# Start-up reordering: split load of the first image, weight loads on the ScalarE queue, earlier value projection for image 1

A Trainium2 kernel in raw Bass, reviewed for correctness before it was run.

## The reference

~~~python
import numpy as np
import jax
import jax.numpy as jnp
def _softmax(x, axis=-1):
    return jax.nn.softmax(x, axis=axis)
def _gelu(x):
    return jax.nn.gelu(x, approximate=True)
def _silu(x):
    return jax.nn.silu(x)
def _sigmoid(x):
    return jax.nn.sigmoid(x)
def _layernorm(x, axis=-1, eps=1e-05):
    m = jnp.mean(x, axis=axis, keepdims=True)
    v = jnp.var(x, axis=axis, keepdims=True)
    return (x - m) / jnp.sqrt(v + eps)
def _scatter_add(tgt, idx, src, axis=0):
    return tgt.at[idx].add(src)
def _segment_sum(src, seg, n):
    return jax.ops.segment_sum(src, seg, n)
kernel_name = 'mk_conv_attn_hybrid_d2_conv_nchw128_r2_78ef41'
def setup_inputs(seed: int=0):
    np.random.seed(seed)
    _w = jnp.asarray
    def _rec_inputs():
        import jax
        import jax.numpy as jnp
        _gk = jax.random.key(seed)
        x = -0.0005207 + 1.001 * jax.random.normal(jax.random.fold_in(_gk, 1), (4, 64, 32, 32), jnp.float32)
        return x
    x = _rec_inputs()
    def _L0_conv_setup():
        import jax, jax.numpy as jnp
        import numpy as np
        B, C, H, W = (4, 64, 32, 32)
        MEDIA_C = 32
        key = jax.random.key(seed)
        ks = jax.random.split(key, 5)
        return {'x': jax.random.normal(ks[0], (B, C, H, W), dtype=jnp.float32), 'wq': jax.random.normal(ks[1], (MEDIA_C, C), dtype=jnp.float32) * (1.0 / np.sqrt(C)), 'wk': jax.random.normal(ks[2], (MEDIA_C, C), dtype=jnp.float32) * (1.0 / np.sqrt(C)), 'wv': jax.random.normal(ks[3], (MEDIA_C, C), dtype=jnp.float32) * (1.0 / np.sqrt(C)), 'wo': jax.random.normal(ks[4], (C, MEDIA_C), dtype=jnp.float32) * (1.0 / np.sqrt(MEDIA_C))}
    _L0_conv_all = _L0_conv_setup()
    _L0_conv_in = {k: v for k, v in _L0_conv_all.items() if k in ('wq', 'wk', 'wv', 'wo')}
    del _L0_conv_all
    def _L1_attn_setup():
        import jax, jax.numpy as jnp
        import numpy as np
        key = jax.random.key(seed)
        inputs = jax.random.normal(key, (4, 2048, 64), dtype=jnp.float32)
        return {'inputs': inputs}
    _L1_attn_all = _L1_attn_setup()
    _L1_attn_in = {k: v for k, v in _L1_attn_all.items() if k in ()}
    del _L1_attn_all
    def _L1_ffn_setup():
        import jax, jax.numpy as jnp
        import numpy as np
        B, N, D, C, E, K = (8, 4096, 64, 64, 8, 2)
        key = jax.random.key(seed)
        k0, k1, k2 = jax.random.split(key, 3)
        x = jax.random.normal(k0, (B, N, D), dtype=jnp.float32)
        router_w = jax.random.normal(k1, (D, E), dtype=jnp.float32) * 0.05
        router_b = jnp.zeros((E,), dtype=jnp.float32)
        expert_w = jax.random.normal(k2, (E, D, C), dtype=jnp.float32) * (1.0 / np.sqrt(D))
        expert_b = jnp.zeros((E, C), dtype=jnp.float32)
        return {'x': x, 'router_w': router_w, 'router_b': router_b, 'expert_w': expert_w, 'expert_b': expert_b}
    _L1_ffn_all = _L1_ffn_setup()
    _L1_ffn_in = {k: v for k, v in _L1_ffn_all.items() if k in ('router_w', 'router_b', 'expert_w', 'expert_b')}
    del _L1_ffn_all
    return {'x': x, 'L0_conv_wq': _L0_conv_in['wq'], 'L0_conv_wk': _L0_conv_in['wk'], 'L0_conv_wv': _L0_conv_in['wv'], 'L0_conv_wo': _L0_conv_in['wo'], 'L1_ffn_router_w': _L1_ffn_in['router_w'], 'L1_ffn_router_b': _L1_ffn_in['router_b'], 'L1_ffn_expert_w': _L1_ffn_in['expert_w'], 'L1_ffn_expert_b': _L1_ffn_in['expert_b']}
def reference(x, L0_conv_wq, L0_conv_wk, L0_conv_wv, L0_conv_wo, L1_ffn_router_w, L1_ffn_router_b, L1_ffn_expert_w, L1_ffn_expert_b):
    import jax
    import jax.numpy as jnp
    def _L0_conv_ref(x, wq, wk, wv, wo):
        import jax, jax.numpy as jnp
        import numpy as np
        B, C, H, W = (4, 64, 32, 32)
        MEDIA_C = 32
        b, c, h, w = x.shape
        n = h * w
        xf = x.reshape(b, c, n)
        q = jnp.einsum('mc,bcn->bmn', wq, xf)
        k = jnp.einsum('mc,bcn->bmn', wk, xf)
        v = jnp.einsum('mc,bcn->bmn', wv, xf)
        att = jnp.einsum('bmi,bmj->bij', k, q)
        att = jax.nn.softmax(att, axis=2)
        agg = jnp.einsum('bij,bmj->bmi', att, v)
        out = x + jnp.einsum('cm,bmn->bcn', wo, agg).reshape(b, c, h, w)
        return out
    def _L1_attn_ref(inputs):
        import jax, jax.numpy as jnp
        import numpy as np
        scores = jnp.einsum('bqd,bkd->bqk', inputs, inputs)
        weights = jax.nn.softmax(scores, axis=-1)
        out = jnp.einsum('bqk,bkd->bqd', weights, inputs)
        return out
    def _L1_ffn_ref(x, router_w, router_b, expert_w, expert_b):
        import jax, jax.numpy as jnp
        import numpy as np
        B, N, D, C, E, K = (8, 4096, 64, 64, 8, 2)
        router_probs = jax.nn.softmax(x @ router_w + router_b, axis=-1)
        top_p, top_i = jax.lax.top_k(router_probs, K)
        top_p = top_p / jnp.sum(top_p, axis=-1, keepdims=True)
        expert_out = jnp.einsum('bnd,edc->bnec', x, expert_w) + expert_b
        gathered = jnp.take_along_axis(expert_out, top_i[..., None], axis=2)
        return jnp.einsum('bnk,bnkc->bnc', top_p, gathered)
    def _gn(v, G=32, eps=1e-05):
        B_, C_, H_, W_ = v.shape
        g = v.reshape(B_, G, C_ // G, H_, W_)
        m = jnp.mean(g, axis=(2, 3, 4), keepdims=True)
        s = jnp.var(g, axis=(2, 3, 4), keepdims=True)
        return ((g - m) / jnp.sqrt(s + eps)).reshape(v.shape)
    def _ln_c(v, eps=1e-06):
        m = jnp.mean(v, axis=1, keepdims=True)
        s = jnp.var(v, axis=1, keepdims=True)
        return (v - m) / jnp.sqrt(s + eps)
    def _ln_t(v, eps=1e-05):
        m = jnp.mean(v, axis=-1, keepdims=True)
        s = jnp.var(v, axis=-1, keepdims=True)
        return (v - m) / jnp.sqrt(s + eps)
    def _to_tokens(v):
        B_, C_, H_, W_ = v.shape
        return v.reshape(B_, C_, H_ * W_).transpose(0, 2, 1)
    def _from_tokens(t, like):
        B_, C_, H_, W_ = like.shape
        return t.transpose(0, 2, 1).reshape(B_, C_, H_, W_)
    x = _L0_conv_ref(x, L0_conv_wq, L0_conv_wk, L0_conv_wv, L0_conv_wo)
    t = _to_tokens(x)
    t = t + _L1_attn_ref(_ln_t(t))
    t = t + _L1_ffn_ref(_ln_t(t), L1_ffn_router_w, L1_ffn_router_b, L1_ffn_expert_w, L1_ffn_expert_b)
    x = _from_tokens(t, x)
    return x
_drawn_inputs = setup_inputs
def setup_inputs(seed=0):
    import zlib
    import numpy as np
    out = dict(_drawn_inputs(seed))
    spreads = {'L1_ffn_router_b': (0.0, 0.1), 'L1_ffn_expert_b': (0.0, 0.274)}
    factors = {}
    for name, (base, spread) in spreads.items():
        noise = np.random.default_rng([zlib.crc32(name.encode()), seed]).standard_normal(out[name].shape)
        drawn = base * np.exp(spread * noise) if base else spread * noise
        out[name] = jnp.asarray(drawn.astype(out[name].dtype))
    for name, factor in factors.items():
        out[name] = (out[name] * factor).astype(out[name].dtype)
    return out
~~~

## The kernel before

This version passed the check below.

Parts that the change does not touch are left out, as marked.

~~~python
from contextlib import ExitStack
import concourse.bass as bass
from concourse import mybir
ALU = mybir.AluOpType
ACT = mybir.ActivationFunctionType
AX = mybir.AxisListType
F32 = mybir.dt.float32
F32R = mybir.dt.float32r
F16 = mybir.dt.float16
P = 128
B, C, N, M, E = 4, 64, 1024, 32, 8
CHUNK = 512
T = N // P
EPS = 1e-5
ONE = M
ROW = 3 * M
ROOT_C = float(C) ** 0.5
SHIFT = float(C) / 2
RING = 3
DEEP = 4
def per_tile(name, b):
    return [(f"{name}{t}", b) for t in range(T)]
HEAD = [("w3", 0), ("q", 0), ("k", 0), ("vx", 0)] + per_tile("mx", 0) + [("q", 1), ("k", 1), ("vx", 1), ("mr", 0)]
FIRST = [("st0", 0), ("st1", 0), ("mx0", 1), ("st2", 0), ("mx1", 1), ("st3", 0), ("mx2", 1), ("mx3", 1), ("st4", 0),
         ("mx4", 1), ("st5", 0), ("mx5", 1), ("st6", 0), ("mx6", 1), ("st7", 0), ("mx7", 1), ("mr", 1), ("po", 0)]
SECOND = [("st0", 1), ("st1", 1), ("st2", 1), ("q", 2), ("st3", 1), ("k", 2), ("st4", 1), ("vx", 2), ("st5", 1),
          ("uT", 0), ("mx0", 2), ("st6", 1), ("mx1", 2), ("st7", 1), ("mx2", 2)]
THIRD = [("s0", 0), ("mx3", 2), ("s1", 0), ("po", 1), ("mx4", 2), ("s2", 0), ("q", 3), ("s3", 0), ("mx5", 2),
         ("k", 3), ("s4", 0), ("mx6", 2), ("s5", 0), ("uT", 1), ("mx7", 2), ("s6", 0), ("vx", 3), ("s7", 0),
         ("mr", 2), ("mx0", 3), ("mx1", 3)]
FOURTH = [("st0", 2), ("st1", 2), ("mx2", 3), ("st2", 2), ("st3", 2), ("mx3", 3), ("st4", 2), ("st5", 2), ("wT", 0),
          ("st6", 2), ("st7", 2), ("rt", 0), ("mx4", 3)]
FIFTH = [("s0", 1), ("s1", 1), ("mx5", 3), ("po", 2), ("s2", 1), ("s3", 1), ("mx6", 3), ("s4", 1), ("e0", 0),
         ("s5", 1), ("uT", 2), ("mx7", 3), ("e1", 0), ("s6", 1), ("e2", 0), ("s7", 1), ("mr", 3), ("e3", 0)]
SIXTH = [("st0", 3), ("st1", 3), ("st2", 3), ("st3", 3), ("yT", 0), ("st4", 3), ("st5", 3), ("wT", 1), ("st6", 3),
         ("st7", 3), ("rt", 1)]
SEVENTH = [("s0", 2), ("s1", 2), ("po", 3), ("s2", 2), ("s3", 2), ("e0", 1), ("s4", 2), ("e1", 1), ("s5", 2),
           ("uT", 3), ("e2", 1), ("s6", 2), ("e3", 1), ("s7", 2)]
EIGHTH = [("s0", 3), ("s1", 3), ("s2", 3), ("s3", 3), ("yT", 1), ("s4", 3), ("s5", 3), ("wT", 2), ("s6", 3),
          ("rt", 2), ("s7", 3), ("e0", 2)]
TAIL = [("e1", 2), ("e2", 2), ("wT", 3), ("e3", 2), ("rt", 3), ("e0", 3), ("e1", 3), ("e2", 3), ("e3", 3)]
ORDER = HEAD + FIRST + SECOND + THIRD + FOURTH + FIFTH + SIXTH + SEVENTH + EIGHTH + TAIL
PLACE = {use: (n % RING, n) for n, use in enumerate(ORDER)}
def chunk(h):
    return slice(h * CHUNK, (h + 1) * CHUNK)
def col(tile):
    return (tile % 2) * CHUNK + (tile // 2) * P
def build(nc, x, wq, wk, wv, wo, rw, rb, ew, eb, out):
    ctx = ExitStack()
    with ctx:
        def sb(name, shape, dt=F32):
            return ctx.enter_context(nc.sbuf_tensor(name, shape, dt))
        def sem(name):
            return ctx.enter_context(nc.semaphore(name))
# ... lines 55 to 62 left out
        ramp = sb("ramp", [P, T, E])
        w3 = sb("w3", [ROW, 2, C])
        wo4 = sb("wo4", [C, 4, M])
        w1 = sb("w1", [P, 2, 3, M], F32R)
        w2 = sb("w2", [P, 2, 3, M], F32R)
        vx1 = sb("vx1", [P, M + C], F32R)
# ... lines 69 to 78 left out
        tile_mask = sb("tile_mask", [T * E, T])
        xin = sb("xin", [P, B, N])
        xst = two("xst", [P, N], F32R)
        qst = two("qst", [P, N], F32R)
# ... lines 83 to 122 left out
        gate_t = sb("gate_t", [T * E, P])
        prod = sb("prod", [P, T // 2, E, 2, C])
        half = sb("half", [P, E // 2, 2, C])
        quart = sb("quart", [P, E // 4, 2, C])
        ysum = sb("ysum", [P, T, C])
        ybias = sb("ybias", [P, T, C])
        yres = sb("yres", [P, T, C])
        y = sb("y", [P, T, C])
        ring = ctx.enter_context(nc.psum_tensor("ring", [P, RING, 2, CHUNK], F32))
        acc1 = ctx.enter_context(nc.psum_tensor("acc1", [P, CHUNK], F32))
        acc2 = ctx.enter_context(nc.psum_tensor("acc2", [P, CHUNK], F32))
        sum2 = [acc2, acc2, acc2, acc1]
        gates_at = [acc1, acc1, acc2, acc2]
        s_fill = sem("ring_filled")
        s_const = sem("const_ready")
        s_filler = sem("filler_ready")
        s_pool = sem("pool_step")
        s_shift = sem("shift_ready")
        s_w3 = sem("w3_loaded")
        s_wol = sem("wo_loaded")
        s_ew = sem("experts_loaded")
        s_x = [sem(f"x_loaded{b}") for b in range(B)]
        s_wr1 = sem("weights_rounded")
        s_wts = sem("weights_split")
        s_woT = sem("wo_turned")
        s_wblk = sem("wo_blk_ready")
        s_er = sem("experts_rounded")
        s_es = sem("experts_split")
        s_xr = sem("x_rounded")
        s_xs = sem("x_split")
        s_qr = sem("q_rounded")
        s_kr = sem("k_rounded")
        s_qk0 = sem("chunk_projected")
        s_qs = sem("q_split")
        s_ks = sem("k_split")
        s_vx = sem("v_and_x_ready")
        s_mx = sem("rowmax_ready")
        s_nm = sem("negmax_split")
        s_mrow = sem("maxrow_ready")
        s_p1 = sem("probs1_ready")
        s_av1 = sem("agg_summed")
        s_agg = sem("agg_ready")
        s_po = sem("projection_read")
# ... lines 166 to 209 left out
        def release(name, b):
            table = {"w3": (s_wts, 3), "q": (s_qs, b + 2), "k": (s_ks, b + 2), "vx": (s_vx, 2 * b + 2),
                     "mr": (s_mrow, 2 * b + 2), "po": (s_po, b + 1), "uT": (s_z, 2 * b + 2),
                     "wT": (s_ws, b + 1), "rt": (s_lg, b + 1), "yT": (s_ob, b + 1)}
            if name in table:
                return table[name]
            family, at = {"mx": s_mx, "st": s_p1, "s": s_p2, "e": s_prod}[name[:-1]], int(name[-1])
            return family, (T // 2 if name[0] == "e" else T) * b + at + 1
        def filled(engine, name, b):
            buf, n = PLACE[(name, b)]
            engine.wait_ge(s_fill, n + 1)
            return ring[:, buf]
        def flat(buf):
            return buf.rearrange("p a n -> p (a n)")
        class Steps:
            def __init__(self, engine, s, per_image, b):
                self.engine, self.s, self.per, self.base, self.n = engine, s, per_image, b * per_image, 0
            def then(self, instruction):
                self.n += 1
                instruction.then_inc(self.s, 1)
                self.engine.wait_ge(self.s, self.base + self.n)
            def end(self):
                assert self.n == self.per, (self.n, self.per)
        block = ctx.enter_context(nc.Block())
        @block.sync
        def _(sp):
            def load_x(b):
                for h in range(2):
                    sp.dma_start(xin[h * C:(h + 1) * C, b, :], x[b].rearrange("c h w -> c (h w)")).then_inc(s_x[b], 16)
            load_x(0)
            for n, w in enumerate((wq, wk, wv)):
                sp.dma_start(w3[n * M:(n + 1) * M, :, :], w.unsqueeze(1).to_broadcast([M, 2, C])).then_inc(s_w3, 16)
            sp.wait_ge(s_const, 1)
            for h in range(2):
                sp.dma_start(wo4[:, 2 * h, :], wo).then_inc(s_wol, 16)
            load_x(1)
            for h in range(2):
                sp.dma_start(e_in[h * C:(h + 1) * C, :, :], ew.rearrange("e d c -> d e c")).then_inc(s_ew, 16)
                sp.dma_start(r_in[h * C:(h + 1) * C, :], rw).then_inc(s_ew, 16)
            sp.dma_start(rb_all[:, :], rb.rearrange("(a e) -> a e", a=1).to_broadcast([P, E])).then_inc(s_ew, 16)
            for t in range(T):
                sp.dma_start(eb_in[t * E:(t + 1) * E, :], eb).then_inc(s_ew, 16)
            for b in range(2, B):
                load_x(b)
            flat_out = out.rearrange("b c h w -> (b c) (h w)")
            for b in range(B - 1):
                sp.wait_ge(s_ob, b + 1)
                for h in range(2):
                    sp.dma_start(flat_out[b * C:(b + 1) * C, chunk(h)], ob[b % 2][h * C:(h + 1) * C, :]).then_inc(s_out[b % 2], 16)
            b = B - 1
            for half_sum in range(2):
                sp.wait_ge(s_ob, B + half_sum)
                lo, hi = half_sum * CHUNK // 2, (half_sum + 1) * CHUNK // 2
                for h in range(2):
                    sp.dma_start(flat_out[b * C:(b + 1) * C, h * CHUNK + lo:h * CHUNK + hi],
                                 ob[b % 2][h * C:(h + 1) * C, lo:hi]).then_inc(s_out[b % 2], 16)
            sp.wait_ge(s_out[0], 2 * 32)
            sp.wait_ge(s_out[1], 3 * 32)
        @block.gpsimd
        def _(pool):
# ... lines 270 to 301 left out
            def split_x(b):
                pool.wait_ge(s_xr, b + 2)
                first = xst[b % 2][C:P, :]
                pool.tensor_tensor(first, xin[C:P, b, :], first.bitcast(F32), ALU.subtract).then_inc(s_xs, 1)
                pool.wait_ge(s_xs, b + 2)
            def sum_pair(b, g):
# ... lines 308 to 341 left out
            for b, pairs in ((2, (1, 2, 3)), (3, (0, 1, 2))):
                for n, g in enumerate(pairs):
                    pool.wait_ge(s_prod, (T // 2) * b + g + 1)
                    pool.tensor_tensor(prod[:, g, 0:E // 2], prod[:, g, 0:E // 2], prod[:, g, E // 2:E],
                                       ALU.add).then_inc(s_half, 1)
        @block.tensor
        def _(pe):
            taken = iter(range(len(ORDER)))
            def take(name, b):
                buf, n = PLACE[(name, b)]
                assert n == next(taken), (name, b)
                if n >= RING:
                    pe.wait_ge(*release(*ORDER[n - RING]))
                return ring[:, buf]
            def project_qk(name, b):
# ... lines 357 to 360 left out
                for h in range(2):
                    if b == 0 and which == 0:
                        pe.wait_ge(s_xs, h + 1)
                    rows = xst[b % 2][:, h * CHUNK:(h + 1) * CHUNK]
                    pe.matmul(buf[0:ROW, h, :], w1[:, which].rearrange("p r m -> p (r m)"), rows, start=True, stop=False)
                    mm = pe.matmul(buf[0:ROW, h, :], w2[:, which].rearrange("p r m -> p (r m)"), rows, start=False, stop=True)
                    if b == 0 and h == 0:
                        mm.then_inc(s_qk0, 1)
                mm.then_inc(s_fill, 1)
            def project_v(b):
                buf = take("vx", b)
                for tile in range(T):
                    toks = xst[b % 2][:, col(tile):col(tile) + P]
                    o = (tile % 4) * (M + C)
                    pe.matmul(buf[:, tile // 4, o:o + M + C], toks, vx1[:, :], start=True, stop=False)
                    mm = pe.matmul(buf[:, tile // 4, o:o + M + C], toks, vx2[:, :], start=False, stop=True)
                mm.then_inc(s_fill, 1)
            def max_scores(b, tile):
                buf = take(f"mx{tile}", b)
                if tile == 0:
# ... lines 381 to 386 left out
                mm.then_inc(s_fill, 1)
            def max_row(b):
                buf = take("mr", b)
                pe.wait_ge(s_nm, 2 * (b + 1))
                for tile in range(T):
                    c = col(tile)
                    mm = pe.matmul(flat(buf)[0:ROW + 2, c:c + P], nmax[:, tile, :], ident_r[:, :], start=True, stop=True)
                mm.then_inc(s_fill, 1)
            def scores1(b, j):
# ... lines 396 to 440 left out
            def u_transposed(b):
# ... lines 442 to 444 left out
                for which in (1, 0):
                    for tile in range(T):
                        c = col(tile)
                        mm = pe.transpose(buf[:, which, :].bitcast(F16)[:, c:c + P],
                                          uhl[:, tile, which:which + 2, :].rearrange("p a c -> p (a c)"), ident_h[:, :])
                    if which:
                        mm.then_inc(s_uT, 1)
# ... lines 452 to 492 left out
            def experts(b, g):
                buf = take(f"e{g}", b)
                products = [(w, e) for w in (w_hi[b % 2], w_lo[b % 2]) for e in (e1, e2)]
                for n, (w, e) in enumerate(products):
                    for h in range(2):
                        rows = slice(h * C, (h + 1) * C)
# ... lines 499 to 508 left out
                pe.wait_ge(s_gt, b + 1)
                pe.matmul(gates_at[b][:, :], gate_t[:, :], eb_blk[:, :, :].rearrange("p t c -> p (t c)"),
                          start=True, stop=True).then_inc(s_gb, 1)
            def start_sums(b, tiles, bank):
                for t in tiles:
                    pe.matmul(bank[:, t % len(tiles) * P:(t % len(tiles) + 1) * P],
                              tok2[b % 2][:, 2 * t:2 * t + 2, :].rearrange("p h c -> p (h c)"), ident[:, :],
                              start=(t == tiles[0]), stop=False)
                for t in tiles:
                    pe.matmul(bank[:, t % len(tiles) * P:(t % len(tiles) + 1) * P],
                              eb_blk[:, 2 * t:2 * t + 2, :].rearrange("p h c -> p (h c)"), gate_t[:, :],
                              start=False, stop=False)
            def add_experts(b, t, n, where, last):
                for e in range(n):
                    mm = pe.matmul(where, prod[:, t, e].rearrange("p h c -> p (h c)"), ident[:, :],
                                   start=False, stop=(last and e == n - 1))
                mm.then_inc(s_sums, 1)
            def keep_clock(n, bank=acc1):
                for _ in range(n):
                    pe.matmul(bank[:, :], filler[:, 0:P], filler[:, :], start=True, stop=True)
            pe.wait_ge(s_filler, 1)
            keep_clock(9)
            buf = take("w3", 0)
            pe.wait_ge(s_const, 2)
            pe.wait_ge(s_w3, 3 * 16)
            pe.transpose(buf[:, 0, 0:ROW], w3[:, :, :].rearrange("p a c -> p (a c)"), ident[0:ROW, 0:ROW]).then_inc(s_fill, 1)
            keep_clock(2)
            pe.wait_ge(s_wts, 3)
            project_qk("q", 0)
            project_qk("k", 0)
            project_v(0)
            for tile in range(T):
                max_scores(0, tile)
                if tile >= RING - 1:
                    keep_clock(2)
            pe.wait_ge(s_wol, 2 * 16)
            pe.transpose(acc2[:, 0:C], wo4[:, :, :].rearrange("p a m -> p (a m)"), ident[0:C, 0:C]).then_inc(s_woT, 1)
            project_qk("q", 1)
            project_qk("k", 1)
            project_v(1)
            max_row(0)
            keep_clock(4)
            scores1(0, 0)
            scores1(0, 1)
            max_scores(1, 0)
            scores1(0, 2)
            weigh_pair1(0, 0)
            max_scores(1, 1)
            scores1(0, 3)
            max_scores(1, 2)
            max_scores(1, 3)
            scores1(0, 4)
            weigh_pair1(0, 2)
            max_scores(1, 4)
            scores1(0, 5)
            max_scores(1, 5)
            scores1(0, 6)
            weigh_pair1(0, 4)
            max_scores(1, 6)
            scores1(0, 7)
            max_scores(1, 7)
            weigh_pair1(0, 6)
            max_row(1)
            project_out(0)
            scores1(1, 0)
# ... lines 574 to 580 left out
            weigh_pair1(1, 2)
            project_v(2)
            scores1(1, 5)
            u_transposed(0)
            max_scores(2, 0)
            scores1(1, 6)
            weigh_pair1(1, 4)
            max_scores(2, 1)
            scores1(1, 7)
            max_scores(2, 2)
            scores2(0, 0)
            weigh_pair1(1, 6)
            max_scores(2, 3)
            scores2(0, 1)
            project_out(1)
            max_scores(2, 4)
            scores2(0, 2)
            weigh_pair2(0, 0)
            project_qk("q", 3)
            scores2(0, 3)
            max_scores(2, 5)
            project_qk("k", 3)
            scores2(0, 4)
            weigh_pair2(0, 2)
            max_scores(2, 6)
            scores2(0, 5)
            u_transposed(1)
            max_scores(2, 7)
            scores2(0, 6)
            weigh_pair2(0, 4)
            project_v(3)
            scores2(0, 7)
            max_row(2)
            max_scores(3, 0)
            max_scores(3, 1)
            weigh_pair2(0, 6)
            scores1(2, 0)
            scores1(2, 1)
            att2_transposed(0)
            max_scores(3, 2)
            scores1(2, 2)
            weigh_pair1(2, 0)
            scores1(2, 3)
            max_scores(3, 3)
            scores1(2, 4)
            weigh_pair1(2, 2)
# ... lines 627 to 631 left out
            route(0)
            max_scores(3, 4)
            scores2(1, 0)
            weigh_pair1(2, 6)
            scores2(1, 1)
            max_scores(3, 5)
            project_out(2)
            scores2(1, 2)
            gates_transposed(0)
            weigh_pair2(1, 0)
            scores2(1, 3)
            max_scores(3, 6)
            expert_bias(0)
            scores2(1, 4)
# ... lines 646 to 648 left out
            u_transposed(2)
            max_scores(3, 7)
            experts(0, 1)
            scores2(1, 6)
            weigh_pair2(1, 4)
            experts(0, 2)
            scores2(1, 7)
            max_row(3)
            experts(0, 3)
            weigh_pair2(1, 6)
# ... lines 659 to 746 left out
        def _(act):
            def round_x(b):
                act.wait_ge(s_x[b], 32)
                act.activation(xst[b % 2][:, :], xin[:, b, :], ACT.Copy).then_inc(s_xr, 1)
            def round_q(b):
                act.activation(qst[b % 2][0:ROW, :], flat(filled(act, "q", b))[0:ROW, :], ACT.Copy).then_inc(s_qr, 1)
            def round_k(b):
                act.activation(kst[b % 2][0:ROW, :], flat(filled(act, "k", b))[0:ROW, :], ACT.Copy).then_inc(s_kr, 1)
            def values(b):
                buf = filled(act, "vx", b)
                b4 = buf[:, :, 0:4 * (M + C)].rearrange("p a (t c) -> p a t c", c=M + C)
                act.activation(val[b % 2][:, :, 0:M].rearrange("p (a t) c -> p a t c", a=2), b4[:, :, :, 0:M],
                               ACT.Copy).then_inc(s_vx, 1)
                if b >= 2:
                    act.wait_ge(s_tk1, b - 1)
                act.activation(xt[b % 2][:, :, :].rearrange("p (a t) c -> p a t c", a=2), b4[:, :, :, M:M + C],
                               ACT.Copy).then_inc(s_vx, 1)
            def max_row(b):
                buf = filled(act, "mr", b)
                act.activation(kst[b % 2][ROW:ROW + 2, 0:CHUNK], buf[ROW:ROW + 2, 0, :], ACT.Copy).then_inc(s_mrow, 1)
            def exp1(b, j):
                act.activation(prob1[:, j % DEEP, :], flat(filled(act, f"st{j}", b)), ACT.Exp).then_inc(s_p1, 1)
# ... lines 769 to 771 left out
            def copy_agg(b):
                act.wait_ge(s_av1, b + 1)
                act.activation(agg[:, :], acc1[:, :], ACT.Copy).then_inc(s_agg, 1)
            def copy_att2(b):
                act.wait_ge(s_av2, b + 1)
                act.activation(att2[:, :], sum2[b][:, :], ACT.Copy).then_inc(s_att2, 1)
            def copy_high(b):
                act.wait_ge(s_un, b + 1)
                act.activation(uhl[:, :, 2, :], u[b % 2][:, :, :], ACT.Copy).then_inc(s_uh, 1)
            def stack_swapped(b):
                buf, _ = PLACE[("uT", b)]
                act.wait_ge(s_uT, b + 1)
                act.activation(zsw[b % 2][:, :], ring[:, buf, 1, :].bitcast(F16), ACT.Copy).then_inc(s_z, 1)
            def round_w(b):
                act.activation(w_hi[b % 2][:, :], filled(act, "wT", b)[:, 0, :], ACT.Copy).then_inc(s_wr, 1)
            def gap_exp(b):
                act.wait_ge(s_gap, b + 1)
                act.activation(gm[:, 3, :], gm[:, 2, :], ACT.Exp).then_inc(s_eg, 1)
            def copy_gates(b):
                act.wait_ge(s_gT, b + 1)
                act.activation(gate_t[:, :], gates_at[b][0:T * E, 0:P], ACT.Copy).then_inc(s_gt, 1)
            def copy_bias(b):
                act.wait_ge(s_gb, b + 1)
                if b:
                    act.wait_ge(s_y, b)
                act.activation(ybias[:, :, :].rearrange("p t c -> p (t c)"), gates_at[b][:, :], ACT.Copy).then_inc(s_gbs, 1)
            def result(b):
                buf = filled(act, "yT", b)
                if b >= 2:
                    act.wait_ge(s_out[b % 2], 32)
                act.activation(ob[b % 2][:, :], buf[:, 0, :], ACT.Copy).then_inc(s_ob, 1)
            act.wait_ge(s_x[0], 32)
            for h in range(2):
                act.activation(xst[0][:, chunk(h)], xin[:, 0, chunk(h)], ACT.Copy).then_inc(s_xr, 1)
            buf = filled(act, "w3", 0)
            for r in range(3):
                act.activation(w1[:, :, r, :], buf[:, 0, 0:2 * M].rearrange("p (a m) -> p a m", a=2), ACT.Copy).then_inc(s_wr1, 1)
            act.activation(vx1[:, 0:M], buf[:, 0, 2 * M:3 * M], ACT.Copy).then_inc(s_wr1, 1)
            for name, dst, s_rounded in (("q", qst[0], s_qr), ("k", kst[0], s_kr)):
                k, used = PLACE[(name, 0)]
                for h in range(2):
                    if h == 0:
                        act.wait_ge(s_qk0, 1 if name == "q" else 2)
                    else:
                        act.wait_ge(s_fill, used + 1)
                    act.activation(dst[0:ROW, chunk(h)], ring[0:ROW, k, h, :], ACT.Copy).then_inc(s_rounded, 1)
            act.wait_ge(s_const, 3)
            values(0)
            round_x(1)
            round_q(1)
            round_k(1)
            values(1)
            max_row(0)
            for j in range(3):
                exp1(0, j)
            round_x(2)
            exp1(0, 3)
            act.wait_ge(s_ew, (5 + T) * 16)
            act.activation(e1[:, :], e_in[:, :, :].rearrange("p e c -> p (e c)"), ACT.Copy).then_inc(s_er, 1)
            act.wait_ge(s_const, 5)
            for h in range(2):
                rows = slice(h * C, (h + 1) * C)
                act.activation(r_blk[rows, h, 0, :], r_in[rows, :], ACT.Copy).then_inc(s_er, 1)
            exp1(0, 4)
            exp1(0, 5)
            round_x(3)
            exp1(0, 6)
            exp1(0, 7)
            copy_agg(0)
            max_row(1)
            exp1(1, 0)
            exp1(1, 1)
            round_q(2)
# ... lines 845 to 848 left out
            copy_high(0)
            values(2)
            exp1(1, 5)
            stack_swapped(0)
# ... lines 853 to 865 left out
            exp2(0, 6)
            values(3)
            exp2(0, 7)
            max_row(2)
            copy_att2(0)
            exp1(2, 0)
# ... lines 872 to 889 left out
            exp2(1, 7)
            max_row(3)
            copy_att2(1)
            exp1(3, 0)
# ... lines 894 to 930 left out
            act.wait_ge(s_sums, 4)
            act.activation(ob[0][:, :], acc1[:, :], ACT.Copy).then_inc(s_ob, 1)
            copy_gates(3)
            b = B - 1
            act.wait_ge(s_out[b % 2], 32)
            act.wait_ge(s_sums, 6)
            act.activation(ob[b % 2][:, 0:CHUNK // 2], acc1[:, 0:CHUNK // 2], ACT.Copy).then_inc(s_ob, 1)
            act.wait_ge(s_sums, 8)
            act.activation(ob[b % 2][:, CHUNK // 2:CHUNK], acc2[:, 0:CHUNK // 2], ACT.Copy).then_inc(s_ob, 1)
        @block.vector
        def _(dve):
            def wide(a, n):
                return a.unsqueeze(2).to_broadcast([P, T, n])
            def split_q(b):
                dve.wait_ge(s_qr, b + 2)
                lo = qst[b % 2][M:2 * M, :]
                dve.tensor_tensor(lo, flat(filled(dve, "q", b))[M:2 * M, :], lo.bitcast(F32), ALU.subtract).then_inc(s_qs, 1)
            def split_k(b):
                dve.wait_ge(s_kr, b + 2)
                lo = kst[b % 2][2 * M:3 * M, :]
                dve.tensor_tensor(lo, flat(filled(dve, "k", b))[2 * M:3 * M, :], lo.bitcast(F32), ALU.subtract).then_inc(s_ks, 1)
            def row_max(b, tile):
                dve.tensor_reduce(rowmax[:, tile:tile + 1], flat(filled(dve, f"mx{tile}", b)), AX.X, ALU.max).then_inc(s_mx, 1)
            def negate_max(b):
                dve.wait_ge(s_mx, T * (b + 1))
                hi = nmax[:, :, ROW:ROW + 1]
                rm = rowmax[:, :].unsqueeze(2)
                dve.tensor_scalar(hi, rm, -1.0, None, ALU.mult).then_inc(s_nm, 1)
                dve.wait_ge(s_nm, 2 * b + 1)
                dve.scalar_tensor_tensor(out=nmax[:, :, ROW + 1:ROW + 2], in0=rm, scalar=-1.0, in1=hi.bitcast(F32),
                                         op0=ALU.mult, op1=ALU.subtract).then_inc(s_nm, 1)
            def max_row(b):
                buf = filled(dve, "mr", b)
                dve.tensor_copy(kst[b % 2][ROW:ROW + 2, CHUNK:N], buf[ROW:ROW + 2, 1, :]).then_inc(s_mrow, 1)
            def tokens1(b):
                buf = filled(dve, "po", b)
                po = buf[:, :, 0:4 * (C + 1)].rearrange("p a (t c) -> p a t c", c=C + 1)
                r4 = rinv1[:, :].rearrange("p (a t) -> p a t", a=2).unsqueeze(3)
                dve.reciprocal(r4, po[:, :, :, C:C + 1]).then_inc(s_t1, 1)
                dve.wait_ge(s_t1, b + 1)
                dve.tensor_tensor(tdiv[:, :, :].rearrange("p (a t) c -> p a t c", a=2), po[:, :, :, 0:C],
                                  r4.to_broadcast([P, 2, 4, C]), ALU.mult).then_inc(s_po, 1)
                dve.wait_ge(s_po, b + 1)
                dve.wait_ge(s_vx, 2 * b + 2)
                dve.tensor_tensor(tok1[b % 2][:, :, :], tdiv[:, :, :], xt[b % 2][:, :, :], ALU.add).then_inc(s_tk1, 1)
            def norm_stats(tok, s_tok, stats, sm, cen, s_ln, s_ve, s_cen, b):
                dve.wait_ge(s_tok, b + 1)
                ln = Steps(dve, s_ln, 3, b)
                for tile in range(T):
                    last = dve.bn_stats(stats[:, tile, :], tok[:, tile, :])
                ln.then(last)
                mean_e, var_e, mean_o, var_o = (stats[:, :, k] for k in (1, 2, 4, 5))
# ... lines 983 to 1029 left out
            def top2(b):
# ... lines 1031 to 1033 left out
                dve.tensor_tensor(lg_1[:, :, :], parts[:, :, 0, :],
                                  rb_all[:, :].unsqueeze(1).to_broadcast([P, T, E]), ALU.add).then_inc(s_lg1, 1)
                dve.wait_ge(s_lg1, b + 1)
                dve.tensor_tensor(lg[:, :, :], parts[:, :, 1, :], lg_1[:, :, :], ALU.add).then_inc(s_lg, 1)
                dve.wait_ge(s_lg, b + 1)
                top = Steps(dve, s_top, 9, b)
                dve.tensor_copy(landing[:, :], lg[:, 0, 0:1])
                for tile in range(T):
                    last = dve.max(top8[:, tile, :], lg[:, tile, :])
                top.then(last)
                dve.tensor_tensor(gm[:, 2, :], top8[:, :, 1], top8[:, :, 0], ALU.subtract).then_inc(s_gap, 1)
                both = lg[:, :, :].unsqueeze(1).to_broadcast([P, 2, T, E])
                top.then(dve.tensor_tensor(cand[:, :, :, :], both, top8[:, :, 0:2].rearrange("p t n -> p n t").unsqueeze(3)
                                           .to_broadcast([P, 2, T, E]), ALU.is_equal))
                top.then(dve.tensor_tensor(cand[:, :, :, :], cand[:, :, :, :],
                                           ramp[:, :, :].unsqueeze(1).to_broadcast([P, 2, T, E]), ALU.mult))
                top.then(dve.tensor_reduce(gm[:, 0, :], cand[:, 0, :, :], AX.X, ALU.max))
                top.then(dve.tensor_tensor(pick1[:, :, :], cand[:, 0, :, :], wide(gm[:, 0, :], E), ALU.is_equal))
# ... lines 1052 to 1063 left out
            def weigh_experts(b, g):
                buf = filled(dve, f"e{g}", b)
                if g == 0:
                    dve.wait_ge(s_gate, b + 1)
                if b in (1, 2):
                    dve.wait_ge(s_half, (T // 2) * (b - 1) + g + 1)
                if b == 3:
                    dve.wait_ge(s_sums, g + 1)
                gates = gate[b % 2][:, 2 * g:2 * g + 2, :].unsqueeze(3).to_broadcast([P, 2, E, C])
                dve.tensor_tensor(prod[:, g].rearrange("p e h c -> p h e c"), buf.rearrange("p h (e c) -> p h e c", c=C),
                                  gates, ALU.mult).then_inc(s_prod, 1)
            dve.memset(filler[:, :], 1.0).then_inc(s_filler, 1)
            dve.wait_ge(s_const, 2)
            dve.tensor_copy(ident_r[:, :], ident[:, :])
            dve.tensor_tensor(vx1[:, M:M + C], ident[:, 0:C], ident[:, C:P], ALU.add).then_inc(s_wts, 1)
            dve.memset(shift[:, :], -SHIFT).then_inc(s_shift, 1)
            def split_x0(h):
                dve.wait_ge(s_xr, h + 1)
                lo = xst[0][C:P, chunk(h)]
                dve.tensor_tensor(lo, xin[C:P, 0, chunk(h)], lo.bitcast(F32), ALU.subtract).then_inc(s_xs, 1)
            split_x0(0)
            buf = filled(dve, "w3", 0)
            dve.wait_ge(s_wr1, 4)
            dve.tensor_tensor(w2[:, :, :, :], buf[:, 0, 0:2 * M].rearrange("p (a m) -> p a m", a=2).unsqueeze(2)
                              .to_broadcast([P, 2, 3, M]), w1[:, :, :, :].bitcast(F32), ALU.subtract).then_inc(s_wts, 1)
            dve.memset(vx2[:, M:M + C].bitcast(F32), 0.0)
            dve.tensor_tensor(vx2[:, 0:M], buf[:, 0, 2 * M:3 * M], vx1[:, 0:M].bitcast(F32), ALU.subtract).then_inc(s_wts, 1)
            split_x0(1)
            for name, dst, rows, s_rounded, s_split in (("q", qst[0], slice(M, 2 * M), s_qr, s_qs),
                                                        ("k", kst[0], slice(2 * M, 3 * M), s_kr, s_ks)):
                k, _ = PLACE[(name, 0)]
                for h in range(2):
                    dve.wait_ge(s_rounded, h + 1)
                    lo = dst[rows, chunk(h)]
                    dve.tensor_tensor(lo, ring[rows, k, h, :], lo.bitcast(F32), ALU.subtract).then_inc(s_split, 1)
            for tile in range(T):
                row_max(0, tile)
            dve.wait_ge(s_const, 4)
            negate_max(0)
            split_q(1)
            split_k(1)
            max_row(0)
            dve.wait_ge(s_woT, 1)
            for h in range(2):
                dve.memset(wo_blk[h * C + ONE:h * C + ONE + 1, h, C:C + 1], 1.0)
                dve.tensor_copy(wo_blk[h * C:(h + 1) * C, h, 0:C], acc2[h * C:(h + 1) * C, 0:C]).then_inc(s_wblk, 1)
            for tile in range(5):
                row_max(1, tile)
            dve.wait_ge(s_er, 3)
            dve.tensor_tensor(e2[:, :], e_in[:, :, :].rearrange("p e c -> p (e c)"), e1[:, :].bitcast(F32),
                              ALU.subtract).then_inc(s_es, 1)
            row_max(1, 5)
            for h in range(2):
                rows = slice(h * C, (h + 1) * C)
                dve.tensor_tensor(r_blk[rows, h, 1, :], r_in[rows, :], r_blk[rows, h, 0, :].bitcast(F32),
                                  ALU.subtract).then_inc(s_es, 1)
            dve.tensor_copy(ident_h[:, :], ident[:, :])
            row_max(1, 6)
            row_max(1, 7)
            negate_max(1)
            dve.tensor_copy(ident_h[:, :], ident[:, :])
            max_row(1)
            tokens1(0)
            stats_of_1(0)
# ... lines 1128 to 1130 left out
            dve.wait_ge(s_const, 5)
            dve.tensor_tensor(eb_blk[:, :, :], eb_in[:, :].unsqueeze(1).to_broadcast([T * E, T, C]),
                              tile_mask[:, :].unsqueeze(2).to_broadcast([T * E, T, C]), ALU.mult).then_inc(s_es, 1)
            stack_u(0)
            row_max(2, 0)
# ... lines 1136 to 1148 left out
            negate_max(2)
            max_row(2)
            row_max(3, 0)
            row_max(3, 1)
# ... lines 1153 to 1170 left out
            weigh_experts(0, 2)
            max_row(3)
            weigh_experts(0, 3)
            tokens2(1)
# ... lines 1175 to 1210 left out
_INS = ["x", "L0_conv_wq", "L0_conv_wk", "L0_conv_wv", "L0_conv_wo", "L1_ffn_router_w", "L1_ffn_router_b",
        "L1_ffn_expert_w", "L1_ffn_expert_b"]
def kernel(**inputs):
# ... lines 1214 to 1219 left out
    for name in _INS:
        a = _np.ascontiguousarray(inputs[name])
        arrays[f"in_{name}"] = a
        args.append(nc.dram_tensor(f"in_{name}", a.shape, _mybir.dt.from_np(a.dtype), kind="ExternalInput").ap())
    shape = inputs["x"].shape
    args.append(nc.dram_tensor("out_0", shape, _mybir.dt.float32, kind="ExternalOutput").ap())
# ... lines 1226 to 1228 left out
~~~

## The change

The change shortens the start of the kernel. The first image is loaded in two column chunks with a semaphore each, while the three projection weights are issued from the ScalarE queue, so rounding and splitting of the first chunk begin sooner and `project_qk` can start once `w2` is ready. The rounded weight block is written by one broadcast activation. The value projection of image 1 moves into the row-max phase of image 0 to fill TensorE's wait, and `HEAD` and the consumers' order are rearranged to match.

~~~diff
--- before.py
+++ after.py
@@ -19,9 +19,10 @@
 RING = 3
 DEEP = 4
 def per_tile(name, b):
     return [(f"{name}{t}", b) for t in range(T)]
-HEAD = [("w3", 0), ("q", 0), ("k", 0), ("vx", 0)] + per_tile("mx", 0) + [("q", 1), ("k", 1), ("vx", 1), ("mr", 0)]
+HEAD = [("w3", 0), ("q", 0), ("k", 0), ("vx", 0)] + per_tile("mx", 0)[:6] + [("vx", 1)] + per_tile("mx", 0)[6:] + [
+    ("q", 1), ("k", 1), ("mr", 0)]
 FIRST = [("st0", 0), ("st1", 0), ("mx0", 1), ("st2", 0), ("mx1", 1), ("st3", 0), ("mx2", 1), ("mx3", 1), ("st4", 0),
          ("mx4", 1), ("st5", 0), ("mx5", 1), ("st6", 0), ("mx6", 1), ("st7", 0), ("mx7", 1), ("mr", 1), ("po", 0)]
 SECOND = [("st0", 1), ("st1", 1), ("st2", 1), ("q", 2), ("st3", 1), ("k", 2), ("st4", 1), ("vx", 2), ("st5", 1),
           ("uT", 0), ("mx0", 2), ("st6", 1), ("mx1", 2), ("st7", 1), ("mx2", 2)]
@@ -140,8 +141,9 @@
         s_shift = sem("shift_ready")
         s_w3 = sem("w3_loaded")
         s_wol = sem("wo_loaded")
         s_ew = sem("experts_loaded")
+        s_x0 = [sem(f"x0_part_loaded{part}") for part in range(2)]
         s_x = [sem(f"x_loaded{b}") for b in range(B)]
         s_wr1 = sem("weights_rounded")
         s_wts = sem("weights_split")
         s_woT = sem("wo_turned")
@@ -235,11 +237,12 @@
         def _(sp):
             def load_x(b):
                 for h in range(2):
                     sp.dma_start(xin[h * C:(h + 1) * C, b, :], x[b].rearrange("c h w -> c (h w)")).then_inc(s_x[b], 16)
-            load_x(0)
-            for n, w in enumerate((wq, wk, wv)):
-                sp.dma_start(w3[n * M:(n + 1) * M, :, :], w.unsqueeze(1).to_broadcast([M, 2, C])).then_inc(s_w3, 16)
+            first = x[0].rearrange("c h w -> c (h w)")
+            for part in range(2):
+                for h in range(2):
+                    sp.dma_start(xin[h * C:(h + 1) * C, 0, chunk(part)], first[:, chunk(part)]).then_inc(s_x0[part], 16)
             sp.wait_ge(s_const, 1)
             for h in range(2):
                 sp.dma_start(wo4[:, 2 * h, :], wo).then_inc(s_wol, 16)
             load_x(1)
@@ -526,27 +529,30 @@
             def keep_clock(n, bank=acc1):
                 for _ in range(n):
                     pe.matmul(bank[:, :], filler[:, 0:P], filler[:, :], start=True, stop=True)
             pe.wait_ge(s_filler, 1)
-            keep_clock(9)
+            keep_clock(8)
             buf = take("w3", 0)
             pe.wait_ge(s_const, 2)
             pe.wait_ge(s_w3, 3 * 16)
             pe.transpose(buf[:, 0, 0:ROW], w3[:, :, :].rearrange("p a c -> p (a c)"), ident[0:ROW, 0:ROW]).then_inc(s_fill, 1)
-            keep_clock(2)
-            pe.wait_ge(s_wts, 3)
+            keep_clock(3)
+            pe.wait_ge(s_wts, 2)
             project_qk("q", 0)
             project_qk("k", 0)
+            pe.wait_ge(s_wts, 3)
             project_v(0)
-            for tile in range(T):
+            for tile in range(T - 2):
                 max_scores(0, tile)
-                if tile >= RING - 1:
+                if RING - 1 <= tile < T - 3:
                     keep_clock(2)
+            project_v(1)
+            for tile in range(T - 2, T):
+                max_scores(0, tile)
             pe.wait_ge(s_wol, 2 * 16)
             pe.transpose(acc2[:, 0:C], wo4[:, :, :].rearrange("p a m -> p (a m)"), ident[0:C, 0:C]).then_inc(s_woT, 1)
             project_qk("q", 1)
             project_qk("k", 1)
-            project_v(1)
             max_row(0)
             keep_clock(4)
             scores1(0, 0)
             scores1(0, 1)
@@ -799,14 +805,18 @@
                 buf = filled(act, "yT", b)
                 if b >= 2:
                     act.wait_ge(s_out[b % 2], 32)
                 act.activation(ob[b % 2][:, :], buf[:, 0, :], ACT.Copy).then_inc(s_ob, 1)
-            act.wait_ge(s_x[0], 32)
-            for h in range(2):
+            def round_x0(h):
+                act.wait_ge(s_x0[h], 32)
                 act.activation(xst[0][:, chunk(h)], xin[:, 0, chunk(h)], ACT.Copy).then_inc(s_xr, 1)
+            for n, w in enumerate((wq, wk, wv)):
+                act.dma_start(w3[n * M:(n + 1) * M, :, :], w.unsqueeze(1).to_broadcast([M, 2, C])).then_inc(s_w3, 16)
+            round_x0(0)
             buf = filled(act, "w3", 0)
-            for r in range(3):
-                act.activation(w1[:, :, r, :], buf[:, 0, 0:2 * M].rearrange("p (a m) -> p a m", a=2), ACT.Copy).then_inc(s_wr1, 1)
+            act.activation(w1[:, :, :, :], buf[:, 0, 0:2 * M].rearrange("p (a m) -> p a m", a=2).unsqueeze(2)
+                           .to_broadcast([P, 2, 3, M]), ACT.Copy).then_inc(s_wr1, 1)
+            round_x0(1)
             act.activation(vx1[:, 0:M], buf[:, 0, 2 * M:3 * M], ACT.Copy).then_inc(s_wr1, 1)
             for name, dst, s_rounded in (("q", qst[0], s_qr), ("k", kst[0], s_kr)):
                 k, used = PLACE[(name, 0)]
                 for h in range(2):
@@ -817,11 +827,11 @@
                     act.activation(dst[0:ROW, chunk(h)], ring[0:ROW, k, h, :], ACT.Copy).then_inc(s_rounded, 1)
             act.wait_ge(s_const, 3)
             values(0)
             round_x(1)
+            values(1)
             round_q(1)
             round_k(1)
-            values(1)
             max_row(0)
             for j in range(3):
                 exp1(0, j)
             round_x(2)
@@ -1082,14 +1092,15 @@
                 lo = xst[0][C:P, chunk(h)]
                 dve.tensor_tensor(lo, xin[C:P, 0, chunk(h)], lo.bitcast(F32), ALU.subtract).then_inc(s_xs, 1)
             split_x0(0)
             buf = filled(dve, "w3", 0)
-            dve.wait_ge(s_wr1, 4)
+            dve.wait_ge(s_wr1, 1)
             dve.tensor_tensor(w2[:, :, :, :], buf[:, 0, 0:2 * M].rearrange("p (a m) -> p a m", a=2).unsqueeze(2)
                               .to_broadcast([P, 2, 3, M]), w1[:, :, :, :].bitcast(F32), ALU.subtract).then_inc(s_wts, 1)
+            split_x0(1)
             dve.memset(vx2[:, M:M + C].bitcast(F32), 0.0)
+            dve.wait_ge(s_wr1, 2)
             dve.tensor_tensor(vx2[:, 0:M], buf[:, 0, 2 * M:3 * M], vx1[:, 0:M].bitcast(F32), ALU.subtract).then_inc(s_wts, 1)
-            split_x0(1)
             for name, dst, rows, s_rounded, s_split in (("q", qst[0], slice(M, 2 * M), s_qr, s_qs),
                                                         ("k", kst[0], slice(2 * M, 3 * M), s_kr, s_ks)):
                 k, _ = PLACE[(name, 0)]
                 for h in range(2):
@@ -1100,10 +1111,10 @@
                 row_max(0, tile)
             dve.wait_ge(s_const, 4)
             negate_max(0)
             split_q(1)
+            max_row(0)
             split_k(1)
-            max_row(0)
             dve.wait_ge(s_woT, 1)
             for h in range(2):
                 dve.memset(wo_blk[h * C + ONE:h * C + ONE + 1, h, C:C + 1], 1.0)
                 dve.tensor_copy(wo_blk[h * C:(h + 1) * C, h, 0:C], acc2[h * C:(h + 1) * C, 0:C]).then_inc(s_wblk, 1)
~~~

## The check

The check is the build for the chip, then a run in the instruction-level simulator with its race detector on. The run must end, and the outputs must be finite and agree with the reference within bounds. The ways it can end:

A. it passes
B. a data race: two accesses to the same memory (SBUF, PSUM or DRAM) that nothing orders, a PSUM bank conflict among them
C. a semaphore race: a wait that different increments can meet, or an increment or clear that is not ordered with a wait and can change what the wait sees
D. deadlock or hang: instructions wait on each other for ever, whether the build finds the cycle, the simulator stops, or the run times out
E. NaN or inf turns up in an output or on the way
F. wrong values: finite, but they differ from the reference by more than the check allows
G. a read of memory that was never written or still holds another tile's data, or an access out of bounds
H. the build refuses the kernel: no space, an operand or instruction that the hardware rules do not allow, or a check of the builder such as low-precision accumulation
I. the chip stops the program with an error

## The review, before the run

**Ring order and releases.** The new `HEAD` is w3=0, q0=1, k0=2, vx0=3, mx0..mx5=4..9, vx1=10, mx6=11, mx7=12, q1=13, k1=14, mr0=15. TensorE's calls follow that order, so the assert in `take` holds.
- vx0 waits `s_wts` 3, and mx0, mx1 and mx2 wait `s_qs` 2, `s_ks` 2 and `s_vx` 2.
- vx1 waits `s_mx` 4, mx6 waits 5 and mx7 waits 6.
- q1 waits `s_vx` 4, k1 waits `s_mx` 7 and mr0 waits `s_mx` 8.
- st0 and st1 wait `s_qs` 3 and `s_ks` 3.

**Deadlock.** ScalarE runs `values(0)`, `round_x(1)`, `values(1)`, `round_q(1)`, `round_k(1)`, `max_row(0)`, which is the order of the fills. VectorE's `max_row(0)` before `split_k(1)` needs fill 16. TensorE reaches that fill with `s_mx` 8 and `s_nm` 2, and neither depends on `split_k(1)`. No cycle is visible.

**Loads.** `s_x0[part]` receives two DMAs, total 32, and `round_x0(h)` waits 32. `s_w3` still totals 48. `s_x[0]` is now unused, and no visible line waits on it.

**Weights.** `w2` waits `s_wr1` 1, which is the whole of `w1`. `vx2` waits `s_wr1` 2. `project_qk` waits `s_wts` 2, which covers `w1` and `w2`. `project_v(0)` waits 3, which covers `vx1` and `vx2`. The broadcast shape [P, 2, 3, M] is the one VectorE already reads.

**x of image 0.** `split_x0(h)` waits `s_xr` h+1, and TensorE waits `s_xs` h+1 before each half in `project_qk("q", 0)`. This is sound.

**x of image 1: least trust.** `xst[1]` has two writers. ScalarE's `round_x(1)` gives `s_xr` 3. GpSimd's `split_x(1)` waits for that and gives `s_xs` 3.

The reader is `project_v(1)`, through `toks = xst[b % 2][:, col(tile):col(tile) + P]`. The body of `project_v` is shown whole, and its only wait is the one inside `take`. Earlier, `project_qk("q", 1)` always ran first, and its `s_xs` wait (in the elided lines) covered the value projection. Now `project_v(1)` runs before it.

Besides the start-up waits on `s_filler`, `s_const` and `s_w3`, the waits TensorE has passed by then are `s_wts` 3, `s_xs` 2, `s_qs` 2, `s_ks` 2, `s_vx` 2 and `s_mx` 4.
- `s_vx` 2 comes from `values(0)`, which precedes `round_x(1)` on ScalarE.
- `s_mx` 4 comes from VectorE, which has waited for nothing from ScalarE later than the k rounding.
- The diff's context shows no `s_xs` wait in TensorE's main sequence.

So neither the ScalarE write nor the GpSimd write of `xst[1]` is ordered before the matmuls that read it. Images 2 and 3 keep q before vx and stay covered.

By time it may look right. Four row maxima over 1024 columns take about 4.5 to 5 µs. In the same span ScalarE needs about 1 µs for `values(0)` and 1 µs for `round_x(1)`, and GpSimd about 2 µs for the split. That is luck rather than order, and a race detector that follows semaphores reports it. If GpSimd were late, the matmuls would read rows `C:P` of `xst[1]` before its subtraction had replaced the rounded x there.

**Second doubtful place.** VectorE's `w2` subtraction reads `buf[:, 0, 0:2 * M]` after only `s_wr1` 1. ScalarE's `vx1` copy reads `buf[:, 0, 2 * M:3 * M]` after `round_x0(1)`. Both touch the same bank and partitions, and nothing orders them. The old wait for 4 did. The Trainium skill's PSUM page counts read against read on one bank and quadrant as a collision. `round_x0(1)` separates them by roughly 0.6 µs in time only.

**Numerics.** The arithmetic is unchanged, so wrong values could come only from the unordered reads.

Chances: A 7%, B 84%, C 2%, D 2%, E 1%, F 1%, G 2%, H 1%, I 0%.

Forecast: B

## The result

The version failed with a data race.

~~~text
PsumBankConflict: PSUM bank conflict (core 0): DVE READ(ring) and the earlier Activation READ(ring) both use PSUM bank 0, partitions 0-31, and nothing orders them: the earlier instruction is Activation instruction #7 and engine DVE is only synchronized with Activation instructions through #5. Two engines may not access one 2048-byte PSUM bank within the same 32-partition quadrant at the same time, reads included and whether or not their bytes overlap (here partitions 0-127 on Activation and 0-127 on DVE): the bank is one single-ported RAM per partition and the hardware does not arbitrate. On trn2 the NEFF runs to completion and NRT reports TRAINIUM_NC_ERROR_TYPE_PSUM_COLLISION (NRT_EXEC_COMPLETED_WITH_ERR, code 1004), a colliding read can return corrupted data and a colliding Activation or DVE write is mostly dropped; measured for every pairing of a PE write, an Activation read or write and a DVE read or write in one block, clean across quadrants and across banks. Order the two with a semaphore wait, or put them on different banks. (neuron-cc's scheduler fences such pairs, in a pass concourse does not run; Tile serializes the accesses to each PSUM bank.)
Prior Instruction I-1429 : ACT Activation out=[dt.float32r@vx1_set:[[96, 128], [1, 32]]] in=[dt.float32@ring_set+64:[[3072, 128], [1, 32]], 0, 1, 0] func=ActivationFunctionType.Copy  update:S[weights_rounded]++1
Current Instruction I-1696 : DVE TensorTensor wait:S[weights_rounded]>=1 out=[dt.float32r@w2_set:[[192, 128], [1, 192]]] in=[dt.float32@ring_set:[[3072, 128], [32, 2], [0, 3], [1, 32]], dt.float32@w1_set:[[192, 128], [1, 192]]] op=AluOpType.subtract  update:S[weights_split]++1
~~~

## The repair

A later version passed the same check. Against the failing version:

~~~diff
--- before.py
+++ after.py
@@ -366,18 +366,20 @@
                         pe.wait_ge(s_xs, h + 1)
                     rows = xst[b % 2][:, h * CHUNK:(h + 1) * CHUNK]
                     pe.matmul(buf[0:ROW, h, :], w1[:, which].rearrange("p r m -> p (r m)"), rows, start=True, stop=False)
                     mm = pe.matmul(buf[0:ROW, h, :], w2[:, which].rearrange("p r m -> p (r m)"), rows, start=False, stop=True)
                     if b == 0 and h == 0:
                         mm.then_inc(s_qk0, 1)
                 mm.then_inc(s_fill, 1)
             def project_v(b):
                 buf = take("vx", b)
+                if b:
+                    pe.wait_ge(s_xs, b + 2)
                 for tile in range(T):
                     toks = xst[b % 2][:, col(tile):col(tile) + P]
                     o = (tile % 4) * (M + C)
                     pe.matmul(buf[:, tile // 4, o:o + M + C], toks, vx1[:, :], start=True, stop=False)
                     mm = pe.matmul(buf[:, tile // 4, o:o + M + C], toks, vx2[:, :], start=False, stop=True)
                 mm.then_inc(s_fill, 1)
             def max_scores(b, tile):
                 buf = take(f"mx{tile}", b)
                 if tile == 0:
@@ -809,20 +811,20 @@
             def round_x0(h):
                 act.wait_ge(s_x0[h], 32)
                 act.activation(xst[0][:, chunk(h)], xin[:, 0, chunk(h)], ACT.Copy).then_inc(s_xr, 1)
             for n, w in enumerate((wq, wk, wv)):
                 act.dma_start(w3[n * M:(n + 1) * M, :, :], w.unsqueeze(1).to_broadcast([M, 2, C])).then_inc(s_w3, 16)
             round_x0(0)
             buf = filled(act, "w3", 0)
             act.activation(w1[:, :, :, :], buf[:, 0, 0:2 * M].rearrange("p (a m) -> p a m", a=2).unsqueeze(2)
                            .to_broadcast([P, 2, 3, M]), ACT.Copy).then_inc(s_wr1, 1)
+            act.activation(vx1[:, 0:M], buf[:, 0, 2 * M:3 * M], ACT.Copy).then_inc(s_wr1, 1)
             round_x0(1)
-            act.activation(vx1[:, 0:M], buf[:, 0, 2 * M:3 * M], ACT.Copy).then_inc(s_wr1, 1)
             for name, dst, s_rounded in (("q", qst[0], s_qr), ("k", kst[0], s_kr)):
                 k, used = PLACE[(name, 0)]
                 for h in range(2):
                     if h == 0:
                         act.wait_ge(s_qk0, 1 if name == "q" else 2)
                     else:
                         act.wait_ge(s_fill, used + 1)
                     act.activation(dst[0:ROW, chunk(h)], ring[0:ROW, k, h, :], ACT.Copy).then_inc(s_rounded, 1)
             act.wait_ge(s_const, 3)
@@ -1087,24 +1089,23 @@
             dve.tensor_copy(ident_r[:, :], ident[:, :])
             dve.tensor_tensor(vx1[:, M:M + C], ident[:, 0:C], ident[:, C:P], ALU.add).then_inc(s_wts, 1)
             dve.memset(shift[:, :], -SHIFT).then_inc(s_shift, 1)
             def split_x0(h):
                 dve.wait_ge(s_xr, h + 1)
                 lo = xst[0][C:P, chunk(h)]
                 dve.tensor_tensor(lo, xin[C:P, 0, chunk(h)], lo.bitcast(F32), ALU.subtract).then_inc(s_xs, 1)
             split_x0(0)
             buf = filled(dve, "w3", 0)
-            dve.wait_ge(s_wr1, 1)
+            dve.wait_ge(s_wr1, 2)
             dve.tensor_tensor(w2[:, :, :, :], buf[:, 0, 0:2 * M].rearrange("p (a m) -> p a m", a=2).unsqueeze(2)
                               .to_broadcast([P, 2, 3, M]), w1[:, :, :, :].bitcast(F32), ALU.subtract).then_inc(s_wts, 1)
             split_x0(1)
             dve.memset(vx2[:, M:M + C].bitcast(F32), 0.0)
-            dve.wait_ge(s_wr1, 2)
             dve.tensor_tensor(vx2[:, 0:M], buf[:, 0, 2 * M:3 * M], vx1[:, 0:M].bitcast(F32), ALU.subtract).then_inc(s_wts, 1)
             for name, dst, rows, s_rounded, s_split in (("q", qst[0], slice(M, 2 * M), s_qr, s_qs),
                                                         ("k", kst[0], slice(2 * M, 3 * M), s_kr, s_ks)):
                 k, _ = PLACE[(name, 0)]
                 for h in range(2):
                     dve.wait_ge(s_rounded, h + 1)
                     lo = dst[rows, chunk(h)]
                     dve.tensor_tensor(lo, ring[rows, k, h, :], lo.bitcast(F32), ALU.subtract).then_inc(s_split, 1)
             for tile in range(T):
~~~

## Which parts matter

Each of these was run through the same check:

- the repair without its part at lines 818 to 819 (from `round_x0(1)`) of the failing version: passed the check
- the repair without its part at lines 1101 to 1101 (from `dve.wait_ge(s_wr1, 2)`) of the failing version: passed the check
- only the part of the repair at lines 1096 to 1096 (from `dve.wait_ge(s_wr1, 1)`) of the failing version: failed with a data race ("RaceCondition: Single-core race (core 0) / READ(xst_1) without proper synchronization with prior op WRITE(xst_1) which is Activation instruction #14, but this READ is only synchronized with Activation instructions through #13. / Prior Instruction I-1443 : ACT Activation wait:S[x_loaded1]>=32 out=[dt.float32r@xst_1_set:[[1024, 128], [1, 1024]]] in=[dt.float32@xin_set+1024:[[4096, 128], [1, 1024]], 0, 1, 0] func=ActivationFunctionType.Copy  update:S[x_rounded]++1")
- the repair without its part at lines 375 to 375 (from `for tile in range(T):`) of the failing version: failed with a data race ("RaceCondition: Single-core race (core 0) / READ(xst_1) without proper synchronization with prior op WRITE(xst_1) which is Activation instruction #14, but this READ is only synchronized with Activation instructions through #13. / Prior Instruction I-1443 : ACT Activation wait:S[x_loaded1]>=32 out=[dt.float32r@xst_1_set:[[1024, 128], [1, 1024]]] in=[dt.float32@xin_set+1024:[[4096, 128], [1, 1024]], 0, 1, 0] func=ActivationFunctionType.Copy  update:S[x_rounded]++1")
- only the part of the repair at lines 375 to 375 (from `for tile in range(T):`) of the failing version: failed with a data race, as before
- only the part of the repair at lines 818 to 819 (from `round_x0(1)`) of the failing version: failed with a data race, as before

## Why

**Reported fault.** `take("w3", 0)` uses `PLACE` number 0, so the transposed weights lie in `ring[:, 0]`, half 0. That is 512 fp32, or PSUM bank 0. Two engines read it:
- VectorE's `w2` subtraction reads `buf[:, 0, 0:2 * M]`.
- ScalarE's `vx1` copy reads `buf[:, 0, 2 * M:3 * M]`, the `ring_set+64` of the message.

The columns differ, but the bank and partitions are the same.

Before the change VectorE did `dve.wait_ge(s_wr1, 4)`, which counted three `w1` copies and the `vx1` copy. The change makes one `w1` copy, puts `round_x0(1)` between it and the `vx1` copy, and lowers the wait to `dve.wait_ge(s_wr1, 1)`. One increment proves that ScalarE is done through `w1`, not that the `vx1` copy is done.

The tool's numbers fit a count of ScalarE's code: three `act.dma_start` (1 to 3), `round_x0(0)` (4), `w1` (5), `round_x0(1)` (6), `vx1` (7). VectorE is synchronized through #5, and the `vx1` read is #7. The wait is sufficient for the data `w2` needs, but not for the bank.

**Second fault, hidden behind the first.** `project_v(1)` now runs before `project_qk("q", 1)` and waits for nothing about `xst[1]`. Continuing the count: q copies 8 and 9, k copies 10 and 11, `values(0)` 12 and 13, `round_x(1)` 14. TensorE's best knowledge is `s_vx` 2, taken at mx2, which is #13. The run with only the 1096 part reports exactly this: the write is #14, the read is synchronized through #13. By reading, GpSimd's `split_x(1)` write is equally unordered; no message names it.

**What the repair does.**
- Line 1096, `dve.wait_ge(s_wr1, 2)`, puts the `w2` read after the `vx1` copy. This removes the bank conflict. With it alone the run fails on `xst_1` instead.
- The part at 375, `pe.wait_ge(s_xs, b + 2)`, makes `project_v(1)` wait for `s_xs` 3: two increments from `split_x0` and one from `split_x(1)`. As `split_x(1)` itself waits for `s_xr` 3, the ScalarE write is covered too. Without this part the run fails on `xst_1`. With it alone the run still fails with a data race.
- Moving `vx1` ahead of `round_x0(1)` (818 to 819) is not needed: the repair passed without it, and alone it does not help. It lets the stronger wait be met without sitting behind `round_x0(1)`, presumably for speed.
- Deleting the later `dve.wait_ge(s_wr1, 2)` (1101) is not needed either. That wait is already met, and the repair passed with it kept.

Both needed parts are real orderings, not a silenced check. Neither the pair 1096 and 375 without the other two nor the repair without 1096 was run; that 1096 is needed rests on the code.

**Not settled.** The message names ScalarE's read as the earlier, but the output does not show whether the two reads overlapped in simulated time. Nor does it show whether `xst[1]` was ever read before it was complete, or what any of the reordering does for speed.

## On a chip

Yes, if the accesses meet in time: the Trainium skill's page on PSUM (Partial Sum Buffer) reports that a ScalarE read against a VectorE read of one bank and quadrant raises `PSUM_COLLISION`, with status 1004 and mostly wrong data for the colliding readers, and the tool message names the same error and says that a colliding read can return corrupted data. The unordered read of `xst[1]` could feed TensorE unfinished operands, which rests on the code. Nothing shown says how often either would happen.

## The review in hindsight

The letter was right, and both races were found. The deciding steps were two questions: what each lowered wait still proves, and which waits TensorE had passed before `project_v(1)`. The review's "`s_vx` 2 comes from `values(0)`, which precedes `round_x(1)` on ScalarE" is what the later run shows as #13 against #14.

The ranking did not match the report, though both places were faults. The review gave least trust to `xst[1]` and called the `w2` read the second doubtful place. The tool stopped first on that second place.

The step "`round_x0(1)` separates them by roughly 0.6 µs in time only" holds as a gap if VectorE starts `w2` as soon as `w1` is ready. In VectorE's own queue `split_x0(0)` stands before it, a two-input fp32 operation over 512 columns. By the skill's rates that is about 0.7 µs, while ScalarE's `w1` copy and `round_x0(1)` together take about 0.95 µs. With `w2` itself some 0.35 µs long, the gap can close (estimate, not run). The tool lists ScalarE's read as the earlier one; if that is an order in time, VectorE was later still than this estimate. The lines printed were enough to see this.

The "Weights" paragraph rightly passed the `w2` wait as covering `w1`, and a later paragraph raised the bank. The two belonged together.

## What to carry to other kernels

When a semaphore wait is lowered to the least value its data needs, list everything the old value ordered. A PSUM bank read by two engines in the same 32-partition quadrant needs an order even when the columns differ and both only read.

When a consumer is moved ahead of another, check whether its operands were ordered only by a wait inside the one it used to follow; give it its own wait. After curing the first report, look for a second: here the bank conflict hid the race on `xst[1]`.
